# A change to a kernel

A Trainium2 kernel in raw Bass. Each change is traced through the code before it is run; then its result is given, and at the end why.

## The inputs

From the reference program:

~~~python
kernel_name = 'mk_prb_d4_jaxref_r8_d48a6e'
~~~

The reference program's inputs, by name, type and shape:

~~~text
L0_attn_x: float32 [4, 512, 128]
L0_attn_Wq: float32 [128, 128]
L0_attn_Wk: float32 [128, 128]
L0_attn_Wv: float32 [128, 128]
L0_attn_Wo: float32 [128, 128]
L0_attn_W_down_kv: float32 [128, 32]
L0_attn_W_up_k: float32 [32, 128]
L0_attn_W_up_v: float32 [32, 128]
L0_ffn_U1: float32 [128, 32]
L0_ffn_V1: float32 [32, 512]
L0_ffn_b1: float32 [512]
L0_ffn_U2: float32 [512, 32]
L0_ffn_V2: float32 [32, 128]
L0_ffn_b2: float32 [128]
L1_attn_u: float32 [128]
L1_attn_W: float32 [384, 128]
L1_attn_b: float32 [384]
L1_attn_gamma: float32 [128]
L1_attn_beta: float32 [128]
L1_ffn_w_gate: float32 [352, 128]
L1_ffn_w_up: float32 [352, 128]
L1_ffn_w_down: float32 [128, 352]
L2_attn_basis_q: float32 [32, 128]
L2_attn_phase_q: float32 [128, 32]
L2_attn_amp_q: float32 [128, 32]
L2_attn_basis_k: float32 [32, 128]
L2_attn_phase_k: float32 [128, 32]
L2_attn_amp_k: float32 [128, 32]
L2_attn_basis_v: float32 [32, 128]
L2_attn_phase_v: float32 [128, 32]
L2_attn_amp_v: float32 [128, 32]
L2_attn_basis_o: float32 [32, 128]
L2_attn_phase_o: float32 [128, 32]
L2_attn_amp_o: float32 [128, 32]
L2_ffn_router_w: float32 [128, 32]
L2_ffn_w_gate: float32 [32, 128, 96]
L2_ffn_w_up: float32 [32, 128, 96]
L2_ffn_w_down: float32 [32, 96, 128]
L2_ffn_sh_gate: float32 [128, 256]
L2_ffn_sh_up: float32 [128, 256]
L2_ffn_sh_down: float32 [256, 128]
L2_ffn_sh_gate_w: float32 [128, 1]
L3_attn_wq: float32 [128, 128]
L3_attn_bq: float32 [128]
L3_attn_wk: float32 [128, 128]
L3_attn_bk: float32 [128]
L3_attn_wv: float32 [128, 128]
L3_attn_bv: float32 [128]
L3_attn_wo: float32 [128, 128]
L3_attn_bo: float32 [128]
L3_attn_rot_cos: float32 [512, 4]
L3_attn_rot_sin: float32 [512, 4]
L3_ffn_Wg: float32 [128, 16]
L3_ffn_W1: float32 [16, 128, 256]
L3_ffn_b1: float32 [16, 256]
L3_ffn_W11: float32 [16, 128, 256]
L3_ffn_b11: float32 [16, 256]
L3_ffn_W2: float32 [16, 256, 128]
L3_ffn_b2: float32 [16, 128]
L3_ffn_Ws1: float32 [128, 512]
L3_ffn_bs1: float32 [512]
L3_ffn_Ws11: float32 [128, 512]
L3_ffn_bs11: float32 [512]
L3_ffn_Ws2: float32 [512, 128]
L3_ffn_bs2: float32 [128]
~~~

## The kernel

This version passes the check below. Parts that the changes do not touch are left out, as marked.

~~~python
import numpy as np
from contextlib import ExitStack
import concourse.bass as bass
from concourse import mybir
F32 = mybir.dt.float32
BF16 = mybir.dt.bfloat16
I32 = mybir.dt.int32
ALU = mybir.AluOpType
ACT = mybir.ActivationFunctionType
AX = mybir.AxisListType
NB, S, D = 4, 512, 128
NT = NB * S // 128
H, DH = 16, 8
C0 = 10000.0
MAGIC = 12582912.0
NEG = -3.0e38
CH2 = 26
CH3 = 36
class Queues:
    def __init__(self, nc, ctx):
        self.nc, self.ctx = nc, ctx
        self.names = ("pe", "dve", "act", "pool", "sp")
        self.sem = {n: ctx.enter_context(nc.semaphore("q_" + n)) for n in self.names}
        self.count = {n: 0 for n in self.names}
        self.todo = {n: [] for n in self.names}
        self.seen = {n: {} for n in self.names}
# ... lines 27 to 45 left out
    def _put(self, en, fn, deps, inc):
        waits = self._waits(en, deps)
        def go(e):
            for sem, val in waits:
                e.wait_ge(sem, val)
            ins = fn(e)
            if inc is not None:
                ins.then_inc(*inc)
        self.todo[en].append(go)
    def call(self, en, fn, *deps):
        self.wait_only(en, *deps)
        self.todo[en].append(fn)
    def last(self, en):
        return (en, self.sem[en], self.count[en]) if self.count[en] else None
    def op(self, en, fn, *deps):
        self.count[en] += 1
        self._put(en, fn, deps, (self.sem[en], 1))
        return (en, self.sem[en], self.count[en])
    def quiet(self, en, fn, *deps):
        self._put(en, fn, deps, None)
    def group(self, name):
        return [name, self.ctx.enter_context(self.nc.semaphore("d_" + name)), 0]
    def dma(self, en, grp, out, in_, *deps, **kw):
        grp[2] += 16
        self._put(en, lambda e: e.dma_start(out, in_, **kw), deps, (grp[1], 16))
        return (grp[0], grp[1], grp[2])
    def wait_only(self, en, *deps):
        waits = self._waits(en, deps)
        def go(e):
            for sem, val in waits:
                e.wait_ge(sem, val)
        self.todo[en].append(go)
    def run(self, block):
        @block.tensor
        def _(e):
            for f in self.todo["pe"]:
                f(e)
        @block.vector
        def _(e):
            for f in self.todo["dve"]:
                f(e)
        @block.scalar
        def _(e):
            for f in self.todo["act"]:
                f(e)
        @block.gpsimd
        def _(e):
            for f in self.todo["pool"]:
                f(e)
        @block.sync
        def _(e):
            for f in self.todo["sp"]:
                f(e)
def program(nc, T, out):
    with ExitStack() as ctx:
        build(nc, ctx, T, out)
def build(nc, ctx, T, out):
    q = Queues(nc, ctx)
    def sb(name, shape, dt=F32):
        return ctx.enter_context(nc.sbuf_tensor(name, shape, dt))
    def dve(fn, *deps, chain=True):
        return q.op("dve", fn, *deps, q.last("dve") if chain else None)
    def act(fn, *deps, chain=True):
        return q.op("act", fn, *deps, q.last("act") if chain else None)
    def pool(fn, *deps, chain=True):
        return q.op("pool", fn, *deps, q.last("pool") if chain else None)
    def pe(fn, *deps):
        return q.op("pe", fn, *deps)
    def peq(fn, *deps):
        q.quiet("pe", fn, *deps)
    def mm(o, l, r, st=True, sp=True):
        return lambda e: e.matmul(o, l, r, start=st, stop=sp)
    def copy(en, o, i, *deps, chain=True):
        if en == "act":
            return act(lambda e: e.copy(o, i), *deps, chain=chain)
        if en == "pool":
            return pool(lambda e: e.tensor_copy(o, i), *deps, chain=chain)
        return dve(lambda e: e.tensor_copy(o, i), *deps, chain=chain)
    def tt(o, a, b, op, *deps, chain=True):
        return dve(lambda e: e.tensor_tensor(o, a, b, op), *deps, chain=chain)
    def ts(o, a, s1, s2, op0, op1, *deps, chain=True):
        if op1 is None:
            return dve(lambda e: e.tensor_scalar(o, a, s1, None, op0), *deps, chain=chain)
        return dve(lambda e: e.tensor_scalar(o, a, s1, s2, op0, op1), *deps, chain=chain)
    def stt(o, a, s, b, op0, op1, *deps, chain=True):
        return dve(lambda e: e.scalar_tensor_tensor(out=o, in0=a, scalar=s, in1=b, op0=op0, op1=op1),
                   *deps, chain=chain)
    def actf(o, i, f, *deps, chain=True, **kw):
        return act(lambda e: e.activation(o, i, f, **kw), *deps, chain=chain)
    X = sb("X", [128, NT, D])
    XN = sb("XN", [128, NT, D])
    XT = sb("XT", [128, NB * S])
    YT = XN[:, :, :].rearrange("p n d -> p (n d)")
    RA = sb("RA", [128, 22528])
    RB = sb("RB", [128, 13824])
    PR = [RA[:, 12288 + 2048 * i:12288 + 2048 * i + 2048].rearrange("p (a k) -> p a k", a=4) for i in range(5)]
# ... lines 142 to 146 left out
    QK = sb("QK", [128, 2, 512])
# ... lines 148 to 153 left out
    R = sb("R", [128, 512])
# ... lines 155 to 162 left out
    rs = sb("rs", [128, NT])
    W4 = sb("W4", [128, 4, 128])
    W5 = sb("W5", [128, 3, 128])
    wsm = sb("wsm", [128, 512])
# ... lines 167 to 169 left out
    PS = ctx.enter_context(nc.psum_tensor("PS", [128, 8, 512], F32))
    bank = [PS[:, i, :] for i in range(8)]
    free = [[] for _ in range(8)]
# ... lines 173 to 202 left out
    Y = RB[:, 2048:4096].rearrange("p (u j k) -> p u j k", u=2, j=2)
# ... lines 204 to 210 left out
    d_ones = nc.dram_tensor("d_ones", (3, 4, 512), BF16, kind="Internal").ap()
    t_ones = q.dma("sp", q.group("ones"), d_ones.rearrange("c h t -> (c h t)").rearrange("(p k) -> p k", p=128), oneb[:, 0:48], t_on1)
    NT2, NT3 = 96, 48
    xd = [nc.dram_tensor(f"xd{i}", (n * 128, 128), F32, kind="Internal").ap() for i, n in enumerate((NT2, NT3))]
    yd = [nc.dram_tensor(f"yd{i}", (n * 128, 128), F32, kind="Internal").ap() for i, n in enumerate((NT2, NT3))]
# ... lines 216 to 222 left out
    def stats(src, deps):
        for n in range(NT):
            dve(lambda e, n=n: e.bn_stats(st[:, n, :], src[:, n, :]), deps, chain=False)
        t = q.last("dve")
        for n in range(NT):
            dve(lambda e, n=n: e.bn_aggr(mv[:, n, :], st[:, n, :]), t, chain=False)
        t = ts(sd[:, :], mv[:, :, 1], 1e-5, None, ALU.add, None)
        t = act(lambda e: e.sqrt(sd[:, :], sd[:, :]), t)
        return dve(lambda e: e.reciprocal(rs[:, :], sd[:, :]), t)
    def norm(src, dst, deps):
        t = stats(src, deps)
        toks = []
        for n in range(NT):
            toks.append(ts(dst[:, n, :], src[:, n, :], mv[:, n, 0:1], rs[:, n:n + 1], ALU.subtract, ALU.mult, t, chain=False))
        return toks
    def transpose4(bk, srcs, deps):
        for j, s in enumerate(srcs):
            fn = lambda e, j=j, s=s: e.transpose(bank[bk][0:s.shape[-1], j * 128:j * 128 + s.shape[0]], s, ident[0:s.shape[0], 0:s.shape[0]])
            if j == len(srcs) - 1:
                t = pe(fn, deps, free[bk], t_c)
            else:
                peq(fn, deps, free[bk], t_c)
        return t
    def to_features(src, dst, toks, more=None):
        res = []
        for i in range(4):
            bk = 4 + i
            t = transpose4(bk, [src[:, 4 * i + j, :] for j in range(4)], toks[4 * i:4 * i + 4])
            t = copy("act" if i % 2 else "dve", dst[:, 512 * i:512 * i + 512], bank[bk], t, more, chain=False)
            free[bk] = [t]
            res.append(t)
        return res
    xl = [[] for _ in range(NT)]
    def back_to_x(b, src, dep, bk):
        t = transpose4(bk, [src[:, 128 * j:128 * j + 128] for j in range(4)], [dep])
        xv = X[:, 4 * b:4 * b + 4, :].rearrange("p n d -> p (n d)")
        t2 = tt(xv, bank[bk], xv, ALU.add, t, xl[4 * b:4 * b + 4])
        free[bk] = [t2]
        for j in range(4):
            xl[4 * b + j] = [t2]
        return t, t2
    scr = [nc.dram_tensor(f"scr{i}", (128, 3, 2, 512), BF16, kind="Internal").ap() for i in range(8)]
    scr3 = [nc.dram_tensor(f"scr3{i}", (8, 3, 2, 16, 16, 32), BF16, kind="Internal").ap() for i in range(4)]
    def split_to_dram(layer, b, toks):
        g1 = q.group(f"s{layer * 4 + b}")
        en = pool if layer == 0 else dve
# ... lines 269 to 279 left out
    g_stk = [q.group(f"k{i}") for i in range(4)]
    def stack(layer, n, t_w, wait_buf):
        b, u = n // 4, n % 4
        g2 = g_stk[u]
        for c in range(9):
            for w in range(2):
# ... lines 286 to 288 left out
                else:
                    src = scr3[b][:, part, w, 4 * u:4 * u + 4, :, :].rearrange("d h g t -> d h (g t)")
                t_r = q.dma("sp", g2, stk[8 * c:8 * c + 8, u, w, :, :], src, t_w, wait_buf)
        if layer:
            t_r = q.dma("sp", g2, stk[72:75, u, 1, :, :], d_ones, t_ones, wait_buf)
        return t_r
    def spin(g):
        try:
            next(g)
            return True
        except StopIteration:
            return False
# ... lines 301 to 307 left out
        t2 = dve(lambda e: e.reciprocal(rl[:, :, :], v[:, :, :, 8]), t, st.get("rl"), chain=False)
# ... lines 309 to 312 left out
        free[7] = [t3]
# ... lines 314 to 322 left out
        free[7] = [t]
# ... lines 324 to 327 left out
    def turn():
        turns[0] = 6 - turns[0]
        return turns[0]
    def attention(layer, prep, finish, begin, rate=0.0, moe=None):
# ... lines 332 to 345 left out
        def unit(n):
            return (n // 4) % 4, n % 4
# ... lines 348 to 402 left out
        def exps0(n, u):
            pb, nb = n % 3, n % 4
            for j in range(2):
                qt = 2 * u + j
                t4 = actf(PR[pb][:, qt, :], Y[:, u, j, :], ACT.Exp, st[("y", u)], p_free[pb], chain=False, bias=nm[:, nb, qt:qt + 1])
            exp_t.setdefault(n, []).append(t4)
            y_free[u] = t4
            nm_free[(nb, u)] = t4
# ... lines 411 to 425 left out
        def stage0(n, k):
            for u in range(2):
                if n < total:
                    scores0(n, u)
                if 0 <= k < total:
                    turn0(k, u)
                if n < total:
                    exps0(n, u)
                for kt in (2 * u, 2 * u + 1):
                    value_matmuls(k, kt)
        def rowmax(n, qt):
            u, h = unit(n)
            g = n // 4
            bk = turn()
            t = pe(mm(bank[bk], stk[0:72, u, 0, h, 128 * qt:128 * qt + 128], stk[0:72, u, 1, h, :]), ready[n // 4], free[bk])
            c = 4 * (n % 4) + qt
            t = dve(lambda e: e.tensor_reduce(nmx[:, g % 3, c:c + 1], bank[bk], AX.X, ALU.max, negate=True),
                    t, nm_free.get(g % 3), chain=False)
            free[bk] = [t]
            st["nm"] = t
            if n % 4 == 3 and qt == 3:
                loading.append(maxima(g))
        def weights(n, kt):
            u, h = unit(n)
            bk = 1 + 4 * (kt % 2)
            t = pe(mm(bank[bk], stk[0:75, u, 1, h, 128 * kt:128 * kt + 128], stk[0:75, u, 0, h, :]), m_ready[n // 4], free[bk])
            t = actf(PR[n % 5][:, kt, :], bank[bk], ACT.Exp, t, slot_free[n % 5], chain=False)
            free[bk] = [t]
            evac_t.setdefault(n, []).append(t)
            st_free[n // 4] = q.last("pe")
        def stage2(n, k):
            for i in range(4):
                if n < total:
                    rowmax(n, i)
                if 0 <= k < total:
                    weights(k, i)
                value_matmuls(k, i)
                advance(rate)
        def advance(n):
            st["credit"] += n
            while st["credit"] >= 1.0:
                st["credit"] -= 1.0
                for m in moe:
                    spin(m)
        def load(b):
            old = st.get("tw")
            for x in prep(b, st):
                if st.get("tw") is not old:
                    written[b] = st["tw"]
                    while st["n"] < 16 * (b - 1) + lag:
                        yield
                yield
            written[b] = st["tw"]
            vready[b] = st["tv"]
        lag = 2 if layer == 0 else 8
        nslot = 6 if layer == 0 else 5
        slots = (lambda n: pt_slot[n % 6]) if layer == 0 else (lambda n: PR[n % 5])
        st["credit"] = 0.0
        st["n"] = 0
        for x in load(0):
            pass
        ready[0] = stack(lidx, 0, written[0], list(begin))
        yield
        for n in range(total + lag + 2):
            k = n - lag
            st["n"] = n
            if n < total:
                if n % 16 == 1 and n // 16 + 1 < 4:
                    loading.append(load(n // 16 + 1))
                u = n // 4 + 1
                if n % 4 == 0 and u < 16:
                    ready[u] = stack(lidx, u, written[u // 4], [st_free.get(u - 4), begin])
            (stage0 if layer == 0 else stage2)(n, k)
            for gs in (running, loading):
                for g in list(gs):
                    if not spin(g):
                        gs.remove(g)
        while running:
            for g in list(running):
                if not spin(g):
                    running.remove(g)
        for m in moe or ():
            while spin(m):
                pass
    tn = norm(X, XN, [t_x])
    xt = to_features(XN, XT, tn)
    t_wkv = tt(W4[:, 1, :], W4[:, 1, :], W4[:, 2, :], ALU.add, t_c)
    def bs(b):
        return slice(512 * b, 512 * b + 512)
# ... lines 515 to 518 left out
    for b in range(4):
        t = pe(mm(bank[0][0:32, :], U1, XT[:, bs(b)]), xt[b], t_w0, free[0])
        tp = copy("dve", R[0:32, :], bank[0][0:32, :], t, tprev)
        free[0] = [tp]
# ... lines 523 to 532 left out
        free[3] = [t]
        t2 = copy("dve", OT4[0:32, :], R[32:64, :], t, tprev)
# ... lines 535 to 537 left out
        free[0] = [t]
# ... lines 539 to 544 left out
        free[7] = [t1]
        yield
        t = pe(mm(bank[7], W4[:, 1, :], XT[:, bs(b)]), t_wkv, free[7])
        t2 = copy("act", R[:, :], bank[7], t, st.get("r"), tprev)
        free[7] = [t2]
# ... lines 550 to 552 left out
        t2 = copy("act", lat, bank[7][0:32, :], t, st.get("lat"))
        free[7] = [t2]
        yield
        t = pe(mm(bank[7], Wuk, lat), t2, free[7])
        t3 = copy("act", QK[:, 1, :], bank[7], t)
        free[7] = [t3]
# ... lines 559 to 565 left out
        free[7] = [tv]
# ... lines 567 to 569 left out
    def finish0(b, dep, state):
        t = pe(mm(bank[7], W4[:, 3, :], OTf[:, :]), dep, free[7])
        state["otf"] = t
        t = tt(fin[:, :], bank[7], YT[:, bs(b)], ALU.add, t, state.get("fin"))
        free[7] = [t]
        yield
        t, t2 = back_to_x(b, fin, t, 7)
        state["fin"] = t
        xdone.append(t2)
# ... lines 579 to 614 left out
    tn = norm(X, XN, [xdone])
    XM = RA[:, 16640:18688].rearrange("p (n d) -> p n d", n=16)
# ... lines 617 to 622 left out
        free[bk] = [t]
# ... lines 624 to 627 left out
    free[0] = [t_wt1]
# ... lines 629 to 632 left out
    SC = RA[:, 16400:16432].rearrange("p (u k) -> p u k", u=2)
# ... lines 634 to 688 left out
        free[0] = [t]
# ... lines 690 to 692 left out
    free[0] = [t_wq]
# ... lines 694 to 721 left out
        free[6] = [t]
        back_to_x(b, fin, t, 7)
    x1 = q.last("dve")
    pe1, act1, dve1 = q.last("pe"), q.last("act"), q.last("dve")
# ... lines 726 to 736 left out
    rw = wsm[:, 0:33]
# ... lines 738 to 747 left out
        t_w2a = q.dma("sp", g_w2a, am[:, 32 * i:32 * i + 32], T["L2_attn_amp_" + n])
    tn = norm(X, XN, [x1])
    xt = to_features(XN, XT, tn)
    TWO_PI = 2.0 * np.pi
# ... lines 752 to 770 left out
    t_wt2 = copy("dve", woT2[:, :], bank[0][0:32, 128:256], tp)
    tp = transpose4(1, [bas[0:96, 0, :], bas[0:32, 1, :]], [t_w2a])
    copy("dve", baT2[:, 0:96], bank[1][:, 0:96], tp)
    t_wt2 = copy("dve", baT2[:, 96:128], bank[1][:, 128:160], tp)
    free[0] = free[1] = [t_wt2]
    t_wt2b = q.last("pe")
    resT = R[0:96, :]
    def prep2(b, st):
        buf, w_v = b % 2, st.get(("v", b % 2))
        t = pe(mm(bank[7][0:96, :], baT2[:, 0:96], XT[:, bs(b)]), xt[b], t_wt2, free[7])
        t0 = copy("act", resT[:, :], bank[7][0:96, :], t, st.get("res"))
        free[7] = [t0]
        yield
        t = pe(mm(bank[7], wT2[0:32, :], resT[0:32, :]), t0, free[7])
        t1 = act(lambda e: e.mul(QK[:, 0, :], bank[7], DH ** -0.5), t, st.get("qk"))
        free[7] = [t1]
        yield
        t = pe(mm(bank[7], wT2[32:64, :], resT[32:64, :]), free[7])
        t3 = copy("act", QK[:, 1, :], bank[7], t)
        free[7] = [t3]
        tq, st["tw"] = split_to_dram(1, b, [t1, t3, st.get("parts")])
        st["qk"], st["parts"] = tq, st["tw"]
        yield
        for j in range(4):
            t = pe(mm(bank[7][:, 128 * j:128 * j + 128], resT[64:96, 128 * j:128 * j + 128], wT2[64:96, :]), free[7])
        st["res"] = t
        tv = copy("dve", V9[:, buf, :, :, 0:8], bank[7].rearrange("p (a h d) -> p a h d", a=4, d=8), t, w_v)
        free[7] = [tv]
        st["tv"] = tv
    x2 = []
    def finish2(b, dep, state):
        t = pe(mm(bank[7][0:32, :], baT2[:, 96:128], OTf[:, :]), dep, free[7])
        state["otf"] = t
        t = copy("dve", lat, bank[7][0:32, :], t, state.get("lat"))
        free[7] = [t]
        yield
        t = pe(mm(bank[7], woT2[:, :], lat), t, free[7])
        state["lat"] = t
        t = copy("act", fin[:, :], bank[7], t, state.get("fin"))
        free[7] = [t]
        yield
        t, t2 = back_to_x(b, fin, t, 7)
        state["fin"] = t
        x2.append(t2)
    begin2, beside2 = [pe1, act1, dve1], []
    att2 = attention(2, prep2, finish2, begin2, 2.2, beside2)
    next(att2)
    IDX = RA[:, 8192:8256].bitcast(I32).rearrange("p (n j) -> p n j", j=4)
    WJ = RA[:, 8256:8320].rearrange("p (n j) -> p n j", j=4)
    TE = RA[0:1, 8320:8416].bitcast(I32)
    SG = RA[:, 8416:8432]
    XG = RA[:, 8448:9216].rearrange("p (u t k) -> p u t k", u=3, t=2)
    XGT = RA[:, 9216:9472].rearrange("p (u k) -> p u k", u=2)
    HB = RA[:, 9472:9984].rearrange("p (u k) -> p u k", u=2)
    HT = RA[:, 9984:10496].rearrange("p (u c k) -> p u c k", u=2, c=2)
    YO = RA[:, 10496:10880].rearrange("p (u k) -> p u k", u=3)
    BI = RA[0:54, 10880:11136].bitcast(BF16)
    SELB = RA[0:54, 11136:12288].bitcast(BF16)
    LG = RA[:, 12288:14336]
    RT = RA[0:33, 14336:14848]
    VS = RA[:, 14848:15360]
    EQ = RA[:, 15360:15872]
    MB = RA[:, 15872:16128].bitcast(BF16)
    MC = RA[:, 16128:16416].bitcast(BF16)
    CN = RA[:, 16416:16544].rearrange("p (u e) -> p u e", u=4)
    CM = RA[0:1, 16640:19712]
    V8 = RA[:, 19712:19840].rearrange("p (n e) -> p n e", n=16)
    def routing(ne, k, w, ncol, ntile, wdeps, xt, prior, extra):
        L = LG[:, 0:16 * 40].rearrange("p (n e) -> p n e", n=16)
        E = LG[:, 640:640 + 16 * 36].rearrange("p (n e) -> p n e", n=16)
        M = LG[:, 1280:1280 + 16 * 40].rearrange("p (n e) -> p n e", n=16)
        M8 = LG[:, 1920:2048].rearrange("p (n e) -> p n e", n=16)
        ex = 8 - k
        for n in range(16):
            t = pe(mm(bank[2][:, 33 * (n % 8):33 * (n % 8) + ncol], XT[:, 128 * n:128 * n + 128], w), wdeps, xt, free[2])
            if n % 8 == 7:
                t = copy("dve", L[:, n - 7:n + 1, 0:ncol], bank[2][:, 0:264].rearrange("p (n e) -> p n e", n=8)[:, :, 0:ncol], t, prior)
                free[2] = [t]
        if ncol > ne:
            t = actf(E[:, :, ne], L[:, :, ne], ACT.Sigmoid, t)
            ts(SG[:, :], E[:, :, ne], 0.5, None, ALU.mult, None, t)
# ... lines 852 to 858 left out
        tt(M[:, :, 0:ne], L[:, :, 0:ne], M[:, :, 0:ne], ALU.not_equal)
        t = tt(L[:, :, 0:ne], L[:, :, 0:ne], mxv.broadcast_to([128, 16, ne]), ALU.subtract)
        t_e = actf(E[:, :, 0:ne], L[:, :, 0:ne], ACT.Exp, t)
        m3 = M[:, :, 0:ne]
# ... lines 863 to 867 left out
        for n in range(16):
            t = tt(mc[:, ne * (n + 1):ne * (n + 2)], mc[:, ne * n:ne * (n + 1)], mb[:, ne * n:ne * (n + 1)], ALU.add)
        pe(mm(bank[2][:, 0:16 * ne], trib[:, :], mb, True, False), t, t_tri, free[2])
        t_r = pe(mm(bank[2][:, 0:16 * ne], oneb[:, :], mc[:, 0:16 * ne], False, True), t_on1)
        t = pe(mm(bank[3][:, 0:ne], oneb[:, :], mc[:, 16 * ne:17 * ne]), free[3])
        til, inc, bas_, on_ = [CN[:, i, 0:ne] for i in range(4)]
        t = ts(til, bank[3][:, 0:ne], 1.0 / 128.0, 0.49609375, ALU.mult, ALU.add, t)
        free[3] = [t]
        ts(til, til, MAGIC, None, ALU.add, None)
        ts(til, til, MAGIC, None, ALU.subtract, None)
        dve(lambda e: e.memset(on_, 1.0))
        dve(lambda e: e.tensor_tensor_scan(inc, on_, til, 0.0, ALU.mult, ALU.add))
        tt(bas_, inc, til, ALU.subtract)
        ts(bas_, bas_, 128.0, 1.0, ALU.mult, ALU.add)
        vs = VS[:, 0:16 * ne].rearrange("p (n e) -> p n e", e=ne)
        t = tt(vs, bank[2][:, 0:16 * ne].rearrange("p (n e) -> p n e", e=ne), bas_.unsqueeze(1).broadcast_to([128, 16, ne]), ALU.add, t_r)
        free[2] = [t]
        t = tt(vs, vs, m3, ALU.mult)
        for n in range(16):
            dve(lambda e, n=n: e.max(V8[:, n, :], vs[:, n, :]), t, chain=False)
        ts(EQ[:, 0:16 * k].rearrange("p (n j) -> p n j", j=k), V8[:, :, 0:k], -1.0, None, ALU.add, None)
        t_ix = copy("dve", IDX[:, :, 0:k], EQ[:, 0:16 * k].rearrange("p (n j) -> p n j", j=k))
        cm = CM[:, 0:ntile * ne].rearrange("p (i e) -> p i e", e=ne)
        tt(cm, irow[0:1, 0:ntile].unsqueeze(2).broadcast_to([1, ntile, ne]), inc[0:1, :].unsqueeze(1).broadcast_to([1, ntile, ne]), ALU.is_ge)
        dve(lambda e: e.tensor_reduce(EQ[0:1, 0:ntile], cm, AX.X, ALU.add))
        ts(EQ[0:1, 0:ntile], EQ[0:1, 0:ntile], float(ne - 1), None, ALU.min, None)
        t_te = copy("dve", TE[:, 0:ntile], EQ[0:1, 0:ntile])
        ev = E[:, :, 0:ne]
        tt(ev, ev, m3, ALU.mult, t_e)
        dve(lambda e: e.tensor_reduce(sd[:, :], ev, AX.X, ALU.add))
        dve(lambda e: e.reciprocal(rs[:, :], sd[:, :]))
        t_w = tt(ev, ev, rs[:, :].unsqueeze(2).broadcast_to([128, 16, ne]), ALU.mult)
        eq = EQ[:, 0:16 * ne].rearrange("p (n e) -> p n e", e=ne)
        for j in range(k):
            tt(eq, vs, V8[:, :, j:j + 1].broadcast_to([128, 16, ne]), ALU.is_equal)
            tt(eq, eq, ev, ALU.mult)
            dve(lambda e, j=j: e.tensor_reduce(WJ[:, :, j], eq, AX.X, ALU.add))
        t = ts(WJ[:, :, 0:k], WJ[:, :, 0:k], 0.5, None, ALU.mult, None)
        if extra is not None:
            for i in range(4):
                t2 = transpose4(2 + i % 2, [E[:, 4 * i + j, 0:ne] for j in range(4)], [t_w])
                t2 = copy("act", RT[0:ne, :], bank[2 + i % 2][0:ne, :], t2, q.last("pe"))
                free[2 + i % 2] = [t2]
                for j in range(4):
                    n = 4 * i + j
                    peq(mm(bank[4][:, 128 * j:128 * j + 128], RT[0:ne, 128 * j:128 * j + 128], extra[0], True, False), t2, free[4])
                    t3 = pe(mm(bank[4][:, 128 * j:128 * j + 128], extra[1], extra[2], False, True), extra[3])
                xv = X[:, 4 * i:4 * i + 4, :].rearrange("p n d -> p (n d)")
                t3 = tt(xv, bank[4], xv, ALU.add, t3, xl[4 * i:4 * i + 4])
                free[4] = [t3]
                for j in range(4):
                    xl[4 * i + j] = [t3]
        return [t_ix, t_te, t]
    beg3 = [pe1, act1, dve1, t_wt2, t_wt2b]
    g_w3a = q.group("w3a")
    for i, n in enumerate("qkvo"):
        q.dma("sp", g_w3a, W4[:, i, :], T["L3_attn_w" + n], beg3)
    brow = row1[:, 0:512]
    for i, n in enumerate("qkv"):
        q.dma("sp", g_w3a, brow[:, 128 * i:128 * i + 128], T["L3_attn_b" + n].rearrange("(p c) -> p c", p=1))
    wg3 = wsm[:, 64:80]
    q.dma("sp", g_w3a, wg3, T["L3_ffn_Wg"], beg3)
    BFt = RA[0:18, 19840:20352]
    BPt = RA[0:18, 20352:21120].bitcast(BF16).rearrange("p (c k) -> p c k", c=3)
    SLt = RA[0:54, 21120:22272]
    g_b3 = q.group("b3")
    for c, n in enumerate(("1", "11")):
        q.dma("sp", g_b3, BFt[0:16, 256 * c:256 * c + 256], T["L3_ffn_b" + n], beg3)
        q.dma("sp", g_b3, BFt[16:18, 256 * c:256 * c + 256], T["L3_ffn_bs" + n].rearrange("(s i) -> s i", s=2), beg3)
    t_sl = None
    for i in range(2):
        t = q.dma("sp", g_b3, SLt, T["k_sel3"][:, 1152 * i:1152 * i + 1152], beg3, t_sl)
        t_sl = pool(lambda e, i=i: e.tensor_copy(SELB[:, 1152 * i:1152 * i + 1152], SLt[:, :]), t)
    t_b3 = t
    t = pool(lambda e: e.tensor_copy(BPt[:, 0, :], BFt[:, :]), t_b3)
    t = pool(lambda e: e.tensor_tensor(BFt[:, :], BFt[:, :], BPt[:, 0, :], ALU.subtract), t)
    t = pool(lambda e: e.tensor_copy(BPt[:, 1, :], BFt[:, :]), t)
    t = pool(lambda e: e.tensor_tensor(BPt[:, 2, :], BFt[:, :], BPt[:, 1, :], ALU.subtract), t)
    d_b3 = nc.dram_tensor("d_b3", (3, 18, 512), BF16, kind="Internal").ap()
    g_b3b = q.group("b3b")
    t = q.dma("sp", g_b3b, d_b3.rearrange("c e k -> e c k"), BPt[:, :, :], t)
    t_b3 = q.dma("sp", g_b3b, BI, d_b3.rearrange("c e k -> (c e) k"), t)
    b2w = W5[0:16, 2, :]
    q.dma("sp", g_w3a, b2w, T["L3_ffn_b2"], beg3)
    bo_, bs2_ = wsm[0:1, 96:224], wsm[0:1, 224:352]
    q.dma("sp", g_w3a, bo_, T["L3_attn_bo"].rearrange("(p c) -> p c", p=1))
    q.dma("sp", g_w3a, bs2_, T["L3_ffn_bs2"].rearrange("(p c) -> p c", p=1))
    rc, rsn = bsm[:, 20:24], bsm[:, 24:28]
    q.dma("sp", g_w3a, rc, T["L3_attn_rot_cos"][511:512, :].broadcast_to([128, 4]))
    t_w3a = q.dma("sp", g_w3a, rsn, T["L3_attn_rot_sin"][511:512, :].broadcast_to([128, 4]))
    g_sc = q.group("sc")
    g_xg = [q.group(f"xg{i}") for i in range(3)]
    g_yo = [q.group(f"yo{i}") for i in range(3)]
    g_ga = [q.group(f"ga{i}") for i in range(6)]
    def scatter(d, n, j, *deps):
        g_sc[2] += 16
        q._put("pool", lambda e: e.indirect_dma_start(d, bass.IndirectOffsetOnAxis(ap=IDX[:, n, j:j + 1], axis=0), XN[:, n, :], None),
               deps, (g_sc[1], 16))
        return (g_sc[0], g_sc[1], g_sc[2])
    def gather(g, o, d, n, j, *deps):
        g[2] += 16
        q._put("pool", lambda e: e.indirect_dma_start(o, None, d, bass.IndirectOffsetOnAxis(ap=IDX[:, n, j:j + 1], axis=0)),
               deps, (g[1], 16))
        return (g[0], g[1], g[2])
    def experts(lx, k, ntile, nexp, ff, dn0, shared, gate, bias, t_r, deps, after, slow):
        t_ix, t_te, t_wj = t_r
        nsh = len(shared)
        items = shared + list(range(ntile))
        xg_free, xgt_free, hb_free, ht_free, yo_free = [None] * 3, [None] * 2, [None] * 2, [None] * 2, [None] * 3
        xg_t, xgt_t, hb_t, vals = {}, {}, {}, {}
        sc = [(n, j) for n in range(16) for j in range(k)]
        t_sc = [None]
        stores = []
        def rows(r):
            if r < ntile:
                u = r // 2 % 3
                xg_t[r] = xg_t[r + 1] = q.dma("sp", g_xg[u], XG[:, u, :, :], xd[lx][128 * r:128 * r + 256, :].rearrange("(t p) d -> p t d", p=128), t_sc[0], xg_free[u])
        def turned(i):
            if i >= len(items) or i < nsh:
                return
            r = i - nsh
            u = r // 2 % 3
            def offsets(e):
                v = nc.values_load(TE[0:1, r:r + 1], engines=[mybir.EngineType.PE], min_val=0, max_val=nexp - 1,
                                   skip_runtime_bounds_check_because="a count of experts, cut to the last one on the chip")
                vals[i] = (e.snap(v * (2 * ff)), e.snap(v * (128 * ((ff + 127) // 128)) + dn0), e.snap(v * 128) if bias is not None else None)
            q.call("pe", offsets, t_te)
            t = pe(lambda e: e.transpose(bank[2][:, 0:128], XG[:, u, r % 2, :], ident[:, :]), xg_t[r], free[2])
# ... lines 996 to 998 left out
        def hidden(i):
            if i >= len(items):
                return
            bk = 3 + i % 2
            if i < nsh:
                n, wgu, f, be = items[i][0], items[i][1], items[i][2], items[i][4]
                lhs = XT[:, 128 * n:128 * n + 128]
                t = pe(mm(bank[bk][:, 0:2 * f], lhs, wgu, True, bias is None), deps, free[bk])
                if bias is not None:
                    t = pe(mm(bank[bk][:, 0:2 * f], SELB[:, 128 * be:128 * be + 128], BI[:, :], False, True))
            else:
                f = ff
                lhs = XGT[:, i % 2, :]
                t = pe(lambda e: e.matmul(bank[bk][:, 0:2 * f], lhs, RB[:, bass.ds(vals[i][0], 2 * f)], start=True, stop=bias is None),
                       deps, xgt_t[i], free[bk])
                if bias is not None:
                    t = pe(lambda e: e.matmul(bank[bk][:, 0:2 * f], SELB[:, bass.ds(vals[i][2], 128)], BI[:, :], start=False, stop=True))
                xgt_free[i % 2] = t
            h = HB[:, i % 2, 0:f]
            hb_t[i] = [t, actf(h, bank[bk][:, 0:f], ACT.Tanh, t, hb_free[i % 2], chain=False, scale=0.5)]
        def gated(i):
            if i >= len(items):
                return
            bk = 3 + i % 2
            f = items[i][2] if i < nsh else ff
            h = HB[:, i % 2, 0:f]
            t = hb_t[i]
            t2 = stt(h, h, 1.0, bank[bk][:, 0:f], ALU.add, ALU.mult, t, chain=False)
            t2 = tt(h, h, bank[bk][:, f:2 * f], ALU.mult, t2, chain=False)
            free[bk] = [t[1], t2]
            hb_t[i] = t2
        def hturned(i):
            f = items[i][2] if i < nsh else ff
            m = min(f, 128)
            for c in range(0, f, 128):
                fn = lambda e, c=c: e.transpose(bank[2][0:m, c:c + 128], HB[:, i % 2, c:c + m], ident[:, :])
                t = pe(fn, hb_t[i], free[2])
            hb_free[i % 2] = t
            nc_ = (f + 127) // 128
            t = copy("act", HT[0:m, i % 2, 0:nc_, :], bank[2][0:m, 0:128 * nc_].rearrange("p (c k) -> p c k", k=128), t, ht_free[i % 2], chain=False)
            free[2] = [t]
            hb_t[i] = t
        def down(i):
            f = items[i][2] if i < nsh else ff
            m = min(f, 128)
            nc_ = (f + 127) // 128
            for c in range(nc_):
                if i < nsh:
                    fn = mm(bank[3 + i % 2][:, 0:128], HT[0:m, i % 2, c, :], items[i][3][c], c == 0, c == nc_ - 1)
                else:
                    def fn(e, c=c):
                        return e.matmul(bank[3 + i % 2][:, 0:128], HT[0:m, i % 2, c, :], RB[0:m, bass.ds(vals[i][1] + 128 * c, 128)], start=c == 0, stop=c == nc_ - 1)
                t = pe(fn, hb_t[i], free[3 + i % 2])
            ht_free[i % 2] = t
            if i < nsh:
                n = items[i][0]
                t = stt(X[:, n, :], bank[3 + i % 2][:, 0:128], gate(n), X[:, n, :], ALU.mult, ALU.add, t, xl[n], chain=False)
                xl[n] = [t]
            else:
                r = i - nsh
                t = copy("dve", YO[:, i % 3, :], bank[3 + i % 2][:, 0:128], t, yo_free[i % 3], chain=False)
                yo_free[i % 3] = q.dma("sp", g_yo[i % 3], yd[lx][128 * r:128 * r + 128, :], YO[:, i % 3, :], t)
            free[3 + i % 2] = [t]
        hidden(0)
        yield
        gated(0)
        yield
        for i in range(len(items)):
            left = nsh - 5 - i
            for _ in range(-(-len(sc) // left) if left > 0 else len(sc)):
                t_sc[0] = scatter(xd[lx], *sc.pop(0), t_ix, t_zero, deps)
            r = i - nsh + 4
            if r >= 0 and r % 2 == 0:
                rows(r)
            hturned(i)
            yield
            for _ in range(slow if i < nsh - 4 else 0):
                yield
            hidden(i + 1)
            yield
            gated(i + 1)
            turned(i + 2)
            yield
            down(i)
            yield
        after(q.last("pe"))
        bufs = [XG[:, i, 0, :] for i in range(3)] + [YO[:, i, :] for i in range(3)]
        buf_free = [[xg_free, yo_free]] * 6
        n_ = 0
        for n in range(16):
            for j in range(k):
                u = n_ % 6
                t = gather(g_ga[u], bufs[u], yd[lx], n, j, buf_free[u])
                t = stt(X[:, n, :], bufs[u], WJ[:, n, j:j + 1], X[:, n, :], ALU.mult, ALU.add, t, t_wj, xl[n], chain=False)
                xl[n] = [t]
                buf_free[u] = t
                n_ += 1
                yield
    w3gu = RB[:, 0:9216].rearrange("p (e i) -> p e i", e=18)
    w3d = RB[:, 9216:13824].rearrange("p (c k) -> p c k", k=128)
    g_w3 = q.group("w3")
    w3_t = []
    def load_w3(t):
        for i, (n, shn) in enumerate((("W1", "Ws1"), ("W11", "Ws11"))):
            q.dma("sp", g_w3, w3gu[:, 16:18, 256 * i:256 * i + 256], T["L3_ffn_" + shn].rearrange("h (s i) -> h s i", s=2), t)
            q.dma("sp", g_w3, w3gu[:, 0:16, 256 * i:256 * i + 256], T["L3_ffn_" + n].rearrange("e h i -> h e i"), t)
        q.dma("sp", g_w3, w3d[:, 32:36, :], T["L3_ffn_Ws2"].rearrange("(c p) h -> p c h", p=128), t)
        w3_t.append(q.dma("sp", g_w3, w3d[:, 0:32, :], T["L3_ffn_W2"].rearrange("e i h -> (e i) h").rearrange("(c p) h -> p c h", p=128), t))
    for n in range(16):
        xl[n] = [tn[n]]
    t_r = routing(32, 4, rw, 33, NT2, [t_w2a], xt, [pe1], None)
    shared2 = [(n, s2gu, 256, [s2d[:, c, :] for c in range(2)], None) for n in range(16)]
    moe2 = experts(0, 4, NT2, 32, 96, 6656, shared2, lambda n: SG[:, n:n + 1], None, t_r, [t_w2, xt, tn], lambda t: load_w3(t), 3)
    begin2.extend(q.last(n) for n in ("pe", "dve", "act", "pool"))
    beside2.append(moe2)
    for _ in att2:
        pass
    pe2 = q.last("pe")
    pe2b, act2b, dve2b = q.last("pe"), q.last("act"), q.last("dve")
    tn = norm(X, XN, [xl])
    xt = to_features(XN, XT, tn)
    wT3 = wT[:, 256:512].rearrange("p (c k) -> p c k", c=2)
    wr3 = wT[:, 0:256].rearrange("p (c k) -> p c k", c=2)
    rtm = RA[:, 22272:22528]
    br3 = row1[:, 512:768]
    ones = R[0:1, :]
    t_on = pool(lambda e: e.memset(ones, 1.0), pe2b)
    tp = transpose4(0, [W4[:, i, :] for i in range(4)], [t_w3a])
    copy("dve", fin[:, 0:256], bank[0][:, 0:256], tp)
    t = copy("dve", wT[:, 256:512], bank[0][:, 256:512], tp)
    free[0] = [t]
    def rope(dst, src, np_):
        s4 = src.rearrange("p (g j r) -> p g j r", j=4, r=2)
        d4 = dst.rearrange("p (g j r) -> p g j r", j=4, r=2)
        t4 = rtm[0:np_, 0:128].rearrange("p (g j) -> p g j", j=4)
        cb = rc[0:np_, :].unsqueeze(1).broadcast_to([np_, 32, 4])
        sb_ = rsn[0:np_, :].unsqueeze(1).broadcast_to([np_, 32, 4])
        re, im = s4[:, :, :, 0], s4[:, :, :, 1]
        tt(t4, im, sb_, ALU.mult)
        tt(d4[:, :, :, 0], re, cb, ALU.mult)
        tt(d4[:, :, :, 0], d4[:, :, :, 0], t4, ALU.subtract)
        tt(t4, im, cb, ALU.mult)
        tt(d4[:, :, :, 1], re, sb_, ALU.mult)
        return tt(d4[:, :, :, 1], d4[:, :, :, 1], t4, ALU.add)
    rope(wT[:, 0:256], fin[:, 0:256], 128)
    t_wr = rope(br3, brow[:, 0:256], 1)
    t_bs = tt(bo_, bo_, bs2_, ALU.add)
    def prep3(b, st):
        buf, w_v = b % 2, st.get(("v", b % 2))
        t1 = None
        for w in range(2):
            peq(mm(bank[7], wr3[:, w, :], XT[:, bs(b)], True, False), xt[b], t_wr, t_on, free[7])
            t = pe(mm(bank[7], br3[:, 128 * w:128 * w + 128], ones[:, :], False, True))
            sc = 1.0 / float(np.float32(np.sqrt(8))) if w == 0 else 1.0
            t1 = act(lambda e, w=w, sc=sc: e.mul(QK[:, w, :], bank[7], sc), t, st.get("qk"))
            free[7] = [t1]
            yield
        tq, st["tw"] = split_to_dram(2, b, [t1, st.get("parts")])
        st["qk"], st["parts"] = tq, st["tw"]
        yield
        for j in range(4):
            peq(mm(bank[7][:, 128 * j:128 * j + 128], XT[:, 512 * b + 128 * j:512 * b + 128 * j + 128], wT3[:, 0, :], True, False), free[7])
            t = pe(mm(bank[7][:, 128 * j:128 * j + 128], ones[:, 0:128], brow[:, 256:384], False, True))
        v7 = bank[7].rearrange("p (a k g d) -> p a k g d", a=4, k=4, g=4)
        vo = V9[:, buf, :, :, :].rearrange("p k (a r) s -> p a k r s", r=4)
        first = True
        for r in range(4):
            for g in range(4):
                tv = copy("dve" if r % 2 else "act", vo[32 * g:32 * g + 32, :, :, r, 0:8], v7[32 * r:32 * r + 32, :, :, g, :], t, w_v, chain=False)
        free[7] = [q.last("dve"), q.last("act")]
        st["tv"] = [q.last("dve"), q.last("act")]
    x3 = []
    def finish3(b, dep, state):
        t = pe(mm(bank[7], wT3[:, 1, :], OTf[:, :]), dep, free[7])
        state["otf"] = t
        t = copy("act", fin[:, :], bank[7], t, state.get("fin"))
        free[7] = [t]
        yield
        t, t2 = back_to_x(b, fin, t, 7)
        state["fin"] = t
        x3.append(t2)
    begin3, beside3 = [pe2b, act2b, dve2b], []
    att3 = attention(3, prep3, finish3, begin3, 1.6, beside3)
    next(att3)
    for n in range(16):
        xl[n] = [tn[n]]
    t_r = routing(16, 2, wg3, 16, NT3, [t_w3a], xt, [pe2b, t_sl], (b2w, ones[:, 0:128], bo_, [t_on, t_bs]))
    shared3 = [(n, w3gu[:, 16 + s_, :], 256, [w3d[:, 32 + 2 * s_ + c, :] for c in range(2)], 16 + s_) for n in range(16) for s_ in range(2)]
    moe3 = experts(1, 2, NT3, 16, 256, 9216, shared3, lambda n: 0.5, True, t_r, [w3_t, t_b3, t_sl, xt, tn], lambda t: None, 0)
    begin3.extend(q.last(n) for n in ("pe", "dve", "act", "pool"))
    beside3.append(moe3)
    for _ in att3:
        pass
    return store(q, nc, ctx, out, X, [xl])
def store(q, nc, ctx, out, X, deps):
    g = q.group("out")
    t = q.dma("sp", g, out.rearrange("b s d -> (b s) d").rearrange("(n p) d -> p n d", p=128), X[:, :, :], deps)
    q.wait_only("sp", t)
    block = ctx.enter_context(nc.Block())
    q.run(block)
_INS = ['L0_attn_x', 'L0_attn_Wq', 'L0_attn_Wk', 'L0_attn_Wv', 'L0_attn_Wo', 'L0_attn_W_down_kv', 'L0_attn_W_up_k',
# ... lines 1200 to 1204 left out
        'L2_ffn_sh_up', 'L2_ffn_sh_down', 'L2_ffn_sh_gate_w', 'L3_attn_wq', 'L3_attn_bq', 'L3_attn_wk', 'L3_attn_bk',
        'L3_attn_wv', 'L3_attn_bv', 'L3_attn_wo', 'L3_attn_bo', 'L3_attn_rot_cos', 'L3_attn_rot_sin', 'L3_ffn_Wg',
        'L3_ffn_W1', 'L3_ffn_b1', 'L3_ffn_W11', 'L3_ffn_b11', 'L3_ffn_W2', 'L3_ffn_b2', 'L3_ffn_Ws1', 'L3_ffn_bs1',
        'L3_ffn_Ws11', 'L3_ffn_bs11', 'L3_ffn_Ws2', 'L3_ffn_bs2']
def constants():
    i = np.arange(S, dtype=np.float32)
    decay = np.exp(np.float32(-0.01 * 0.01) * np.abs(i[:, None] - i[None, :])).astype(np.float32)
    sel3 = (np.arange(18 * 128)[None, :] // 128 == np.arange(54)[:, None] % 18).astype(np.float32)
    tri = np.triu(np.ones((128, 128), np.float32), 1)
    iota = np.arange(96, dtype=np.float32)[None, :]
    return {"k_ident": np.eye(128, dtype=np.float32), "k_decay": decay, "k_tri": tri, "k_iota": iota, "k_sel3": sel3}
def kernel(**inputs):
    import numpy as _np
# ... lines 1218 to 1222 left out
    for name in _INS:
        a = _np.ascontiguousarray(inputs[name])
        arrays[f"in_{name}"] = a
        args[name] = nc.dram_tensor(f"in_{name}", a.shape, _mybir.dt.from_np(a.dtype), kind="ExternalInput").ap()
    for name, a in constants().items():
        arrays[name] = a
        args[name] = nc.dram_tensor(name, a.shape, _mybir.dt.from_np(a.dtype), kind="ExternalInput").ap()
    o = nc.dram_tensor("out_0", (NB, S, D), _mybir.dt.float32, kind="ExternalOutput").ap()
# ... lines 1231 to 1234 left out
~~~

## The check

Each version is built for the chip and then run in the instruction-level simulator with its race detector on. The run must end, and the outputs must be finite and agree with the reference within bounds. A version can fail by a data race, a semaphore race, a deadlock, NaN or inf, wrong values, a read of memory that it has not written, or a refusal by the build. The simulator fills memory that was never written with NaN and refuses most reads of bytes that still belong to an earlier tile. The race detector takes semaphore waits and drains, with what follows from them, as order. Queue order serves between TensorE's matmuls and transposes, except in the row-tile case below; on another engine it does not order a compute instruction's write after an earlier compute instruction's read, whatever the distance. It also counts as data races, when nothing orders them, two engines on one PSUM bank and 32-partition quadrant, reads included; two matmuls from different row tiles of one tiling mode into one bank and quadrant; and two Pool instructions in which different Q7 cores both read or both write the same 16 partitions, the cores being counted from each operand's start partition. A wait on an engine's compute instruction covers its earlier compute instructions. Most reads of SBUF or PSUM bytes last written under another tensor's name are refused, padding included.

## Change 1, to the kernel above

~~~diff
--- before.py
+++ after.py
@@ -477,7 +477,7 @@
                 yield
             written[b] = st["tw"]
             vready[b] = st["tv"]
-        lag = 2 if layer == 0 else 8
+        lag = 2 if layer == 0 else 6
         nslot = 6 if layer == 0 else 5
         slots = (lambda n: pt_slot[n % 6]) if layer == 0 else (lambda n: PR[n % 5])
         st["credit"] = 0.0
@@ -813,7 +813,7 @@
         state["fin"] = t
         x2.append(t2)
     begin2, beside2 = [pe1, act1, dve1], []
-    att2 = attention(2, prep2, finish2, begin2, 2.2, beside2)
+    att2 = attention(2, prep2, finish2, begin2, 2.44, beside2)
     next(att2)
     IDX = RA[:, 8192:8256].bitcast(I32).rearrange("p (n j) -> p n j", j=4)
     WJ = RA[:, 8256:8320].rearrange("p (n j) -> p n j", j=4)
@@ -827,7 +827,6 @@
     BI = RA[0:54, 10880:11136].bitcast(BF16)
     SELB = RA[0:54, 11136:12288].bitcast(BF16)
     LG = RA[:, 12288:14336]
-    RT = RA[0:33, 14336:14848]
     VS = RA[:, 14848:15360]
     EQ = RA[:, 15360:15872]
     MB = RA[:, 15872:16128].bitcast(BF16)
@@ -835,7 +834,7 @@
     CN = RA[:, 16416:16544].rearrange("p (u e) -> p u e", u=4)
     CM = RA[0:1, 16640:19712]
     V8 = RA[:, 19712:19840].rearrange("p (n e) -> p n e", n=16)
-    def routing(ne, k, w, ncol, ntile, wdeps, xt, prior, extra):
+    def routing(ne, k, w, ncol, ntile, wdeps, xt, prior):
         L = LG[:, 0:16 * 40].rearrange("p (n e) -> p n e", n=16)
         E = LG[:, 640:640 + 16 * 36].rearrange("p (n e) -> p n e", n=16)
         M = LG[:, 1280:1280 + 16 * 40].rearrange("p (n e) -> p n e", n=16)
@@ -896,27 +895,13 @@
         tt(ev, ev, m3, ALU.mult, t_e)
         dve(lambda e: e.tensor_reduce(sd[:, :], ev, AX.X, ALU.add))
         dve(lambda e: e.reciprocal(rs[:, :], sd[:, :]))
-        t_w = tt(ev, ev, rs[:, :].unsqueeze(2).broadcast_to([128, 16, ne]), ALU.mult)
+        tt(ev, ev, rs[:, :].unsqueeze(2).broadcast_to([128, 16, ne]), ALU.mult)
         eq = EQ[:, 0:16 * ne].rearrange("p (n e) -> p n e", e=ne)
         for j in range(k):
             tt(eq, vs, V8[:, :, j:j + 1].broadcast_to([128, 16, ne]), ALU.is_equal)
             tt(eq, eq, ev, ALU.mult)
             dve(lambda e, j=j: e.tensor_reduce(WJ[:, :, j], eq, AX.X, ALU.add))
         t = ts(WJ[:, :, 0:k], WJ[:, :, 0:k], 0.5, None, ALU.mult, None)
-        if extra is not None:
-            for i in range(4):
-                t2 = transpose4(2 + i % 2, [E[:, 4 * i + j, 0:ne] for j in range(4)], [t_w])
-                t2 = copy("act", RT[0:ne, :], bank[2 + i % 2][0:ne, :], t2, q.last("pe"))
-                free[2 + i % 2] = [t2]
-                for j in range(4):
-                    n = 4 * i + j
-                    peq(mm(bank[4][:, 128 * j:128 * j + 128], RT[0:ne, 128 * j:128 * j + 128], extra[0], True, False), t2, free[4])
-                    t3 = pe(mm(bank[4][:, 128 * j:128 * j + 128], extra[1], extra[2], False, True), extra[3])
-                xv = X[:, 4 * i:4 * i + 4, :].rearrange("p n d -> p (n d)")
-                t3 = tt(xv, bank[4], xv, ALU.add, t3, xl[4 * i:4 * i + 4])
-                free[4] = [t3]
-                for j in range(4):
-                    xl[4 * i + j] = [t3]
         return [t_ix, t_te, t]
     beg3 = [pe1, act1, dve1, t_wt2, t_wt2b]
     g_w3a = q.group("w3a")
@@ -943,15 +928,25 @@
     t = pool(lambda e: e.tensor_tensor(BFt[:, :], BFt[:, :], BPt[:, 0, :], ALU.subtract), t)
     t = pool(lambda e: e.tensor_copy(BPt[:, 1, :], BFt[:, :]), t)
     t = pool(lambda e: e.tensor_tensor(BPt[:, 2, :], BFt[:, :], BPt[:, 1, :], ALU.subtract), t)
+    B2 = W5[0:54, 2, 0:64].bitcast(BF16)
+    BFu = RA[0:18, 22272:22400]
+    BPu = RA[0:18, 19456:19648].bitcast(BF16).rearrange("p (c k) -> p c k", c=3)
+    q.dma("sp", g_b3, BFu[0:16, :], T["L3_ffn_b2"], beg3)
+    q.dma("sp", g_b3, BFu[16:17, :], T["L3_ffn_bs2"].rearrange("(p c) -> p c", p=1), beg3)
+    t_b2 = q.dma("sp", g_b3, BFu[17:18, :], T["L3_attn_bo"].rearrange("(p c) -> p c", p=1), beg3)
+    t2 = pool(lambda e: e.tensor_tensor(BFu, BFu, BFu, ALU.add), t_b2)
+    t2 = pool(lambda e: e.tensor_copy(BPu[:, 0, :], BFu), t2)
+    t2 = pool(lambda e: e.tensor_tensor(BFu, BFu, BPu[:, 0, :], ALU.subtract), t2)
+    t2 = pool(lambda e: e.tensor_copy(BPu[:, 1, :], BFu), t2)
+    t2 = pool(lambda e: e.tensor_tensor(BPu[:, 2, :], BFu, BPu[:, 1, :], ALU.subtract), t2)
+    d_b2 = nc.dram_tensor("d_b2", (3, 18, 128), BF16, kind="Internal").ap()
+    g_b2 = q.group("b2")
+    t2 = q.dma("sp", g_b2, d_b2.rearrange("c e k -> e c k"), BPu, t2)
+    t_b2 = q.dma("sp", g_b2, B2, d_b2.rearrange("c e k -> (c e) k"), t2, beg3)
     d_b3 = nc.dram_tensor("d_b3", (3, 18, 512), BF16, kind="Internal").ap()
     g_b3b = q.group("b3b")
     t = q.dma("sp", g_b3b, d_b3.rearrange("c e k -> e c k"), BPt[:, :, :], t)
     t_b3 = q.dma("sp", g_b3b, BI, d_b3.rearrange("c e k -> (c e) k"), t)
-    b2w = W5[0:16, 2, :]
-    q.dma("sp", g_w3a, b2w, T["L3_ffn_b2"], beg3)
-    bo_, bs2_ = wsm[0:1, 96:224], wsm[0:1, 224:352]
-    q.dma("sp", g_w3a, bo_, T["L3_attn_bo"].rearrange("(p c) -> p c", p=1))
-    q.dma("sp", g_w3a, bs2_, T["L3_ffn_bs2"].rearrange("(p c) -> p c", p=1))
     rc, rsn = bsm[:, 20:24], bsm[:, 24:28]
     q.dma("sp", g_w3a, rc, T["L3_attn_rot_cos"][511:512, :].broadcast_to([128, 4]))
     t_w3a = q.dma("sp", g_w3a, rsn, T["L3_attn_rot_sin"][511:512, :].broadcast_to([128, 4]))
@@ -1042,12 +1037,20 @@
             f = items[i][2] if i < nsh else ff
             m = min(f, 128)
             nc_ = (f + 127) // 128
+            o = bank[3 + i % 2][:, 0:128]
+            if bias is not None:
+                if i < nsh:
+                    fn = mm(o, SELB[:, 128 * items[i][4]:128 * items[i][4] + 128], B2, True, False)
+                else:
+                    fn = lambda e: e.matmul(o, SELB[:, bass.ds(vals[i][2], 128)], B2, start=True, stop=False)
+                peq(fn, free[3 + i % 2])
             for c in range(nc_):
+                first = c == 0 and bias is None
                 if i < nsh:
-                    fn = mm(bank[3 + i % 2][:, 0:128], HT[0:m, i % 2, c, :], items[i][3][c], c == 0, c == nc_ - 1)
+                    fn = mm(o, HT[0:m, i % 2, c, :], items[i][3][c], first, c == nc_ - 1)
                 else:
-                    def fn(e, c=c):
-                        return e.matmul(bank[3 + i % 2][:, 0:128], HT[0:m, i % 2, c, :], RB[0:m, bass.ds(vals[i][1] + 128 * c, 128)], start=c == 0, stop=c == nc_ - 1)
+                    def fn(e, c=c, first=first):
+                        return e.matmul(o, HT[0:m, i % 2, c, :], RB[0:m, bass.ds(vals[i][1] + 128 * c, 128)], start=first, stop=c == nc_ - 1)
                 t = pe(fn, hb_t[i], free[3 + i % 2])
             ht_free[i % 2] = t
             if i < nsh:
@@ -1084,16 +1087,19 @@
         after(q.last("pe"))
         bufs = [XG[:, i, 0, :] for i in range(3)] + [YO[:, i, :] for i in range(3)]
         buf_free = [[xg_free, yo_free]] * 6
-        n_ = 0
-        for n in range(16):
-            for j in range(k):
-                u = n_ % 6
-                t = gather(g_ga[u], bufs[u], yd[lx], n, j, buf_free[u])
-                t = stt(X[:, n, :], bufs[u], WJ[:, n, j:j + 1], X[:, n, :], ALU.mult, ALU.add, t, t_wj, xl[n], chain=False)
+        pairs = [(n, j) for n in range(16) for j in range(k)]
+        got = []
+        for i in range(len(pairs) + 6):
+            if i >= 6:
+                n, j = pairs[i - 6]
+                u = i % 6
+                t = stt(X[:, n, :], bufs[u], WJ[:, n, j:j + 1], X[:, n, :], ALU.mult, ALU.add, got[i - 6], t_wj, xl[n], chain=False)
                 xl[n] = [t]
                 buf_free[u] = t
-                n_ += 1
-                yield
+            if i < len(pairs):
+                got.append(gather(g_ga[i % 6], bufs[i % 6], yd[lx], *pairs[i], buf_free[i % 6]))
+            yield
+            yield
     w3gu = RB[:, 0:9216].rearrange("p (e i) -> p e i", e=18)
     w3d = RB[:, 9216:13824].rearrange("p (c k) -> p c k", k=128)
     g_w3 = q.group("w3")
@@ -1106,7 +1112,7 @@
         w3_t.append(q.dma("sp", g_w3, w3d[:, 0:32, :], T["L3_ffn_W2"].rearrange("e i h -> (e i) h").rearrange("(c p) h -> p c h", p=128), t))
     for n in range(16):
         xl[n] = [tn[n]]
-    t_r = routing(32, 4, rw, 33, NT2, [t_w2a], xt, [pe1], None)
+    t_r = routing(32, 4, rw, 33, NT2, [t_w2a], xt, [pe1])
     shared2 = [(n, s2gu, 256, [s2d[:, c, :] for c in range(2)], None) for n in range(16)]
     moe2 = experts(0, 4, NT2, 32, 96, 6656, shared2, lambda n: SG[:, n:n + 1], None, t_r, [t_w2, xt, tn], lambda t: load_w3(t), 3)
     begin2.extend(q.last(n) for n in ("pe", "dve", "act", "pool"))
@@ -1142,7 +1148,6 @@
         return tt(d4[:, :, :, 1], d4[:, :, :, 1], t4, ALU.add)
     rope(wT[:, 0:256], fin[:, 0:256], 128)
     t_wr = rope(br3, brow[:, 0:256], 1)
-    t_bs = tt(bo_, bo_, bs2_, ALU.add)
     def prep3(b, st):
         buf, w_v = b % 2, st.get(("v", b % 2))
         t1 = None
@@ -1178,13 +1183,13 @@
         state["fin"] = t
         x3.append(t2)
     begin3, beside3 = [pe2b, act2b, dve2b], []
-    att3 = attention(3, prep3, finish3, begin3, 1.6, beside3)
+    att3 = attention(3, prep3, finish3, begin3, 1.5, beside3)
     next(att3)
     for n in range(16):
         xl[n] = [tn[n]]
-    t_r = routing(16, 2, wg3, 16, NT3, [t_w3a], xt, [pe2b, t_sl], (b2w, ones[:, 0:128], bo_, [t_on, t_bs]))
+    t_r = routing(16, 2, wg3, 16, NT3, [t_w3a], xt, [pe2b, t_sl])
     shared3 = [(n, w3gu[:, 16 + s_, :], 256, [w3d[:, 32 + 2 * s_ + c, :] for c in range(2)], 16 + s_) for n in range(16) for s_ in range(2)]
-    moe3 = experts(1, 2, NT3, 16, 256, 9216, shared3, lambda n: 0.5, True, t_r, [w3_t, t_b3, t_sl, xt, tn], lambda t: None, 0)
+    moe3 = experts(1, 2, NT3, 16, 256, 9216, shared3, lambda n: 0.5, True, t_r, [w3_t, t_b3, t_b2, t_sl, xt, tn], lambda t: None, 0)
     begin3.extend(q.last(n) for n in ("pe", "dve", "act", "pool"))
     beside3.append(moe3)
     for _ in att3:
~~~

### Trace

1. The diff in order.
 - `lag` for layers 2 and 3 goes from 8 to 6; rates go 2.2 to 2.44 and 1.6 to 1.5.
 - `RT`, the `extra` argument and its block leave `routing` (banks 2, 3 and 4, X, `xl`).
 - New names: `B2` (W5, 54 rows, slot 2), `BFu` (RA 22272:22400), `BPu` (RA 19456:19648), three DMAs on `g_b3`, five Pool instructions, `d_b2`, group `b2`.
 - `b2w`, `bo_`, `bs2_`, `t_bs` and their loads go.
 - `down` opens with a bias matmul from `SELB` and `B2` into bank 3 + i%2.
 - The gathers are issued six ahead and each pass yields twice.
 - `t_b2` joins the deps of `moe3`.

2. Lag. Does any slot get reused too early with 6? `st_free.get(u - 4)` is needed at n = 4(u-1). The last weights of group u-4 have k = 4u-13, issued at n = 4u-7, which is earlier. PR[0] covers the routing scratch LG. At n = 0 `ready[1]` is built with `begin`, already extended. `rowmax(4)` makes PE wait for it at n = 4, before `weights(0)` at n = 6, and ACT waits on that matmul. That closes it. `maxima(0)` is appended at n = 3 and is spun at n = 3, 4 and 5 before n = 6. Whether `m_ready[0]` is set in three spins lies in left-out lines, so no finding rests there.

3. Bias arithmetic. Pool doubles BFu, so rows 0 to 15 hold 2·b2, row 16 holds 2·bs2 and row 17 holds 2·bo. A routed row is scaled by WJ, already halved, giving w·b2. The shared items use `be` 16 and 17 with gate 0.5, giving bs2 and bo once per token. `(c e) k` puts part c of row e at c·18+e, and `k_sel3` selects partition % 18. The values match the removed block.

4. Bias matmul order. It starts the group with start=True, and c = 0 then has start False. `free[3 + i % 2]` there is `[t[1], t2]` from `gated(i)`, so the tanh and both DVE reads are past. `hidden(i)` has already made PE wait on `deps`, which now holds `t_b2` and `t_sl`. K=54 at row 0 followed by K=128 is TensorE queue order into one bank; both start at row 0. For layer 2, `bias` is None and `first` is c == 0, as it was. This closes.

5. Gathers. For layer 2 there are 64 pairs. At i = 0 to 5 gathers go to buffers 0 to 5. At i = 6 the `stt` reads buffer 0 after `got[0]`, sets `buf_free[0]`, and then gather 6 waits for it. At i = 69 the last `stt` takes pair 63 from buffer 3, and 63 % 6 = 3. Each group has one DMA in flight. This closes.

6. The semaphore of `g_b3`. Counts: four DMAs for BFt bring it to 64. SLt for i = 0 makes 80, and Pool waits for 80. SLt for i = 1 has `t_sl` among its deps, so it is issued only after that Pool copy; its token is 96. In the earlier text nothing more was put on `g_b3`, so 96 meant all six had landed. Now three DMAs follow on the same group:
 `q.dma("sp", g_b3, BFu[0:16, :], T["L3_ffn_b2"], beg3)` for 112, then 128, then `t_b2` at 144.

7. Does anything hold those three until Pool has passed its wait for 96? Their only dep is `beg3`, the same tokens that the BFt DMAs already waited for on SP. The Pool copy of the second half, `SELB[:, 1152 * i:...]`, waits for 96 with `t`. SP meanwhile issues the SLt load (54 partitions, 1152 floats) and the small BFu loads straight after. The next SP instruction that waits for Pool is the store to `d_b2`, after all three.

8. What can meet 96? After the first SLt the count is 80. The second SLt and the three new DMAs can add up to 64 in any mixture. The Trainium skill's DMA page says that a DMA's increments come from engines that finish independently, that an HWDGE transfer on fewer engines posts the rest at once, and that two DMAs in flight on one semaphore let a wait pass early. The single-partition loads of bs2 and bo can do this, and 16 of their increments suffice. So Pool's wait for 96 can be met by BFu increments while SLt is still landing. This is a wait that different increments can meet; `SELB` could then copy old rows. No printed line closes it.

9. Other groups for comparison: `g_w3a` is waited on only at its final `t_w3a`; `g_b3b` orders its second DMA behind its first; `b2` does likewise. `t_b2` at 144 is the group's total and is sound by itself.

10. `BPu` at RA 19456:19648. Who else has those bytes? `CM = RA[0:1, 16640:19712]`, and layer 2 uses 96·32 = 3072 columns, which is up to 19712. So partition 0 of BPu lies inside CM. Layer 2's `tt(cm, ...)` on DVE depends only on the DVE chain. Its printed waits name `t_w2a`, `xt`, `pe1`, `t_tri` and `t_on1`, none of them the Pool work or the `d_b2` store that reads BPu. Some routing lines are left out, but a Pool token there would still not cover the store's read. On the printed lines this is a data race too.

11. `BFu` at 22272 follows SLt's end exactly. PR[4] reaches 22528 and `rtm` begins at 22272; both come after `begin2`, whose extension holds the last Pool token, as in step 2. This closes.

12. Weighing. Two faults remain: the shared `g_b3` wait and the CM overlap. Pool reaches the wait for 96 soon after `beg3`, before it can even write BPu. The DVE write of CM comes later, after the layer 2 routing matmuls and the scan. Three new increments are unordered with the wait by construction, so the forecast is a semaphore race met first, with the CM data race next in rank.

Verdict before the run: it fails with a semaphore race (chance of passing: 4 in 100).

### Result

The version failed with a semaphore race.

~~~text
SemaphoreRace: Pool (I-23101) waits for semaphore $125 d_b3 >= 96, which can be met by SP (I-24250) (incremented it to 96) and also by SP (I-24253) (incremented it to 144): on hardware the wait may pass after either.
~~~

## Trying a fix

Steps 6 to 8 found it: Pool I-23101 waits for `d_b3` >= 96, met by SP I-24250 at 96 or I-24253 at 144. The three `BFu` loads need `g_b2`. Step 10's overlap of `BPu` with `CM` also needs mending; the columns vacated by `RT` serve.

~~~diff
--- before.py
+++ after.py
@@ -931,8 +931,9 @@
     B2 = W5[0:54, 2, 0:64].bitcast(BF16)
     BFu = RA[0:18, 22272:22400]
-    BPu = RA[0:18, 19456:19648].bitcast(BF16).rearrange("p (c k) -> p c k", c=3)
-    q.dma("sp", g_b3, BFu[0:16, :], T["L3_ffn_b2"], beg3)
-    q.dma("sp", g_b3, BFu[16:17, :], T["L3_ffn_bs2"].rearrange("(p c) -> p c", p=1), beg3)
-    t_b2 = q.dma("sp", g_b3, BFu[17:18, :], T["L3_attn_bo"].rearrange("(p c) -> p c", p=1), beg3)
+    BPu = RA[0:18, 14336:14528].bitcast(BF16).rearrange("p (c k) -> p c k", c=3)
+    g_b2 = q.group("b2")
+    q.dma("sp", g_b2, BFu[0:16, :], T["L3_ffn_b2"], beg3)
+    q.dma("sp", g_b2, BFu[16:17, :], T["L3_ffn_bs2"].rearrange("(p c) -> p c", p=1), beg3)
+    t_b2 = q.dma("sp", g_b2, BFu[17:18, :], T["L3_attn_bo"].rearrange("(p c) -> p c", p=1), beg3)
     t2 = pool(lambda e: e.tensor_tensor(BFu, BFu, BFu, ALU.add), t_b2)
     t2 = pool(lambda e: e.tensor_copy(BPu[:, 0, :], BFu), t2)
@@ -941,5 +942,4 @@
     t2 = pool(lambda e: e.tensor_tensor(BPu[:, 2, :], BFu, BPu[:, 1, :], ALU.subtract), t2)
     d_b2 = nc.dram_tensor("d_b2", (3, 18, 128), BF16, kind="Internal").ap()
-    g_b2 = q.group("b2")
     t2 = q.dma("sp", g_b2, d_b2.rearrange("c e k -> e c k"), BPu, t2)
     t_b2 = q.dma("sp", g_b2, B2, d_b2.rearrange("c e k -> (c e) k"), t2, beg3)
~~~

`g_b3` now ends at 96. On `g_b2` Pool waits for 48; the store reaches 64 only after Pool's work, and the `B2` load reaches 80 after SP waits for 64. `BPu` lies between `LG` and `VS`. `PR[1]` covers it, but SP waits for the store before `ready[1]`, which PE waits for first. Scratch use or slot ordering in left-out lines remains the main risk, with the shorter lag behind it. Chance of passing: 80 in 100.

The patched version passed the check.

The run confirms both repairs together, the separate group and the move of `BPu`: no race is reported, and the values hold. Moving the three loads to `g_b2` is one cure, not the only one: left on `g_b3`, they would also be safe if they were ordered after Pool's wait for 96. The patched version was not run on a chip. It cures the semaphore fault, gives up no part of the change and adds no wait for another engine's work. The move of `BPu` was not tested alone, and no run reported the `CM` overlap. The cover by `PR[1]` is read from printed lines; what else uses those columns is partly left out.

## Why change 1 failed

The Trainium skill's DMA page gives the rule: with two DMAs in flight on one semaphore, a later one's increments can fill the count that a wait expects of the earlier one. An added increment is safe when it is ordered after the wait, or after the increments that the wait counted. The new loads had neither order.

Before change 1 nothing followed the second `SLt` load on `g_b3`, so its count was the group's total. A chip can be harmed: Pool could copy `SLt` before its new half has landed, leaving wrong rows in `SELB`.

The trace in hindsight. Steps 6 to 8 decided it, and their counts hold.

Step 10's second fault is sound on the printed lines, but it was not run to a report. The patched version does not have it, since `BPu` moves to 14336:14528, columns that `RT` gave up.

Step 2 left the three spins of `maxima` to left-out lines; the patched version, which keeps lag 6, shows no fault there in the simulator.

To carry over. When a DMA is added to an existing semaphore group, check whether an engine still waits for an intermediate total of that group, and whether the new DMA's increments are ordered after that wait or after the increments that the wait counts.
